# A change to a kernel

A Trainium2 kernel in raw Bass. Each change is traced through the code before it is run; then its result is given, and at the end why.

## The inputs

From the reference program:

~~~python
kernel_name = 'mk_seq_postln_d1_jaxref_r8_d9f477'
~~~

The reference program's inputs, by name, type and shape:

~~~text
L0_attn_u: float32 [4, 1024, 256]
L0_attn_W_in: float32 [1288, 256]
L0_attn_conv_w: float32 [768, 1, 4]
L0_attn_conv_b: float32 [768]
L0_attn_dt_bias: float32 [8]
L0_attn_A_log: float32 [8]
L0_attn_D: float32 [8]
L0_attn_norm_w: float32 [512]
L0_attn_W_out: float32 [256, 512]
L0_ffn_gate_w: float32 [16, 256]
L0_ffn_sgate_w: float32 [1, 256]
L0_ffn_w13: float32 [16, 352, 256]
L0_ffn_w2: float32 [16, 256, 176]
L0_ffn_shared_gate_up_w: float32 [1408, 256]
L0_ffn_shared_down_w: float32 [256, 704]
~~~

## The kernel

This version passes the check below. Parts that the changes do not touch are left out, as marked.

~~~python
from contextlib import ExitStack
import concourse.bass as bass
from concourse import mybir
F32 = mybir.dt.float32
F32R = mybir.dt.float32r
I32 = mybir.dt.int32
U32 = mybir.dt.uint32
ALU = mybir.AluOpType
ACT = mybir.ActivationFunctionType
AX = mybir.AxisListType
P = 128
DM = 256
KD = DM // P
DI = 512
KI = DI // P
NS = 128
NH = 8
HD = DI // NH
CONV = DI + 2 * NS
NG = CONV // P
# ... lines 21 to 33 stand in the diff
NSL = 704 // FI
REGION = NC * P + P
TILES = NC * TOPK + NE
RING = 8
YROW = DM + 2 * TOPK
# ... lines 39 to 44 left out
def met(count):
    return START + count
def primed(count):
    return 16 + count
def prime(pool, kept, sems):
    for j, s in enumerate(sems):
        pool.dma_start(kept.spare[j:j + 1, :], kept.padrow[0:1, 0:1]).then_inc(s, 16)
def start(nc, sems):
    with nc.Block() as block:
        @block.sync
        def _(sp):
            for s in sems:
                sp.sem_inc(s, START)
class Steps:
    def __init__(self, eng, sem, base=0):
        self.eng, self.sem, self.base, self.n = eng, sem, base, 0
    def done(self, ins, apart=False):
        self.n += 1
        ins.then_inc(self.sem, 1)
        self.eng.wait_ge(self.sem, self.base + self.n)
        if apart:
            waits_end(self.eng)
# ... lines 67 to 73 left out
def bc(ap, where, shape):
    return ap.unsqueeze(where).to_broadcast(shape)
def build(nc, uT, u, w_in, conv_w, conv_b, dt_bias, a_log, d_skip, norm_w, w_out, gate, up, down, out):
    with ExitStack() as whole:
        def keep(name, shape, dt=F32):
            return whole.enter_context(nc.sbuf_tensor(name, shape, dt))
        kept = Kept(
# ... lines 81 to 91 left out
            banks=[whole.enter_context(nc.psum_tensor(f"bank{i}", [P, 512], F32)) for i in range(8)],
# ... lines 93 to 96 left out
def mamba(nc, kept, uT, u, w_in, conv_w, conv_b, dt_bias, a_log, d_skip, norm_w, w_out, gate, up, down):
    ident, ones, half, place = kept.ident, kept.ones, kept.half, kept.place
    PA, PX, PG, PD, PY, PO = kept.banks[0:2], kept.banks[2], kept.banks[3], kept.banks[4:6], kept.banks[6], kept.banks[7]
    with ExitStack() as ctx:
        def sb(name, shape, dt=F32):
            return ctx.enter_context(nc.sbuf_tensor(name, shape, dt))
        looped = []
        def sem(name):
            looped.append(once(name))
# ... lines 106 to 115 stand in the diff
        dtb = sb("dtb", [P, NH])
        ah = sb("ah", [P, NH])
        dsk = sb("dsk", [P, NH])
# ... lines 119 to 137 stand in the diff
        xs = sb("xs", [P, DI])
        xD = sb("xD", [P, DI])
# ... lines 140 to 146 stand in the diff
        state = sb("state", [P, DI])
        ss = sb("ss", [P, 1])
        msq = sb("msq", [P, 1])
        rms = sb("rms", [P, 1])
        res = sb("res", [P, DM])
        bst = sb("bst", [P, 6])
        mv = sb("mv", [P, 2])
        vare = sb("vare", [P, 1])
# ... lines 155 to 161 stand in the diff
        topi = sb("topi", [P, 8], U32)
        chf = sb("chf", [P, TOPK])
# ... lines 164 to 176 left out
        gs = sb("gs", [P, 2, FI])
        hb = sb("hb", [P, 2, FI])
        hT = sb("hT", [HF, 2, 2, P])
# ... lines 180 to 185 stand in the diff
        acc_out = [sem("acc_out0"), sem("acc_out1")]
        padded = once("padded_end")
        pa_made = sem("pa_made")
# ... lines 189 to 194 left out
        dA_ready = sem("dA_ready")
# ... lines 196 to 203 left out
        dAw_ready = sem("dAw_ready")
        diff_made = sem("diff_made")
# ... lines 206 to 209 left out
        z_made = sem("z_made")
# ... lines 211 to 216 left out
        yg_ready = sem("yg_ready")
# ... lines 218 to 222 left out
        res_ready = sem("res_ready")
        var_ready = sem("var_ready")
# ... lines 225 to 231 stand in the diff
        mask_ready = sem("mask_ready")
        rank_made = sem("rank_made")
# ... lines 234 to 238 left out
        hT_ready = sem("hT_ready")
        dn_made = sem("dn_made")
# ... lines 241 to 250 stand in the diff
            return slice(c * w, c * w + w)
        def heads(ap):
            return ap.rearrange("p (h d) -> p h d", h=NH)
        def over(ap):
            return bc(ap, 2, [P, NH, HD])
        def uses(more):
# ... lines 257 to 271 left out
        def bank_of(key, more):
            return PA[plans[more].index(key) % 2]
        def wait_pa(pe, b, key, more):
# ... lines 275 to 285 left out
            turn(BATCH - 1, False)
        start(nc, looped)
# ... lines 288 to 298 stand in the diff
                    for c in range(CH + 1):
                        if c < CH:
                            sp.wait_ge(res_ready, met(b * CH + max(c - 1, 0)))
                            sp.dma_start(ut[:, c % 2], u[bass.ds(b * SEQ + c * P, P), :]).then_inc(u_in[c % 2], 16)
                        if more and c in (QB - 1, CH - 1):
                            k = c // QB
                            sp.wait_ge(z_made, met(b * CH + c + 1))
                            sp.dma_start(uTb[:, k], uT[:, :, bass.ds((b + 1) * SEQ + k * BLK, BLK)]).then_inc(uT_in[k], 16)
                        if c:
                            sp.wait_ge(acc_ready, met(b * CH + c))
# ... lines 309 to 311 left out
                sp.dma_start(kept.x_rows[NE * REGION:NE * REGION + P, :], kept.padrow[:]).then_inc(padded, 16)
                for j in range(2):
                    sp.wait_ge(acc_out[j], met(NC // 2 * 16))
                sp.wait_ge(padded, 16)
            @block.gpsimd
            def _(pool):
                pool.memset(ident[:], 0.0).then_inc(pool_own, 1)
                pool.memset(incl[:], 1.0).then_inc(pool_own, 1)
                pool.memset(later[:], 1.0).then_inc(pool_own, 1)
# ... lines 321 to 330 left out
                pool.memset(kept.padrow[:, DM + TOPK:DM + 2 * TOPK], -1.0).then_inc(consts, 1)
# ... lines 332 to 337 left out
                pool.affine_select(out=later[:], in_=later[:], compare_op=ALU.is_ge, fill=0.0, base=-1,
# ... lines 339 to 342 left out
                pool.wait_ge(loaded, 16 * LOADS)
                prime(pool, kept, scattered)
# ... lines 345 to 352 stand in the diff
                        if c < CH:
# ... lines 354 to 356 left out
                            pool.tensor_tensor(heads(xs[:]), heads(xtok[:, c % 2]), over(din[:, at(c, NH)]),
# ... lines 358 to 360 left out
                            else:
                                pool.wait_ge(yg_ready, met(b * CH))
# ... lines 363 to 366 left out
                        if 0 < c < CH:
                            pool.wait_ge(y1_ready, met(b * (CH - 1) + c))
                            pool.wait_ge(yg_ready, met(b * CH + c))
                            pool.tensor_tensor(y2[:], y1[:], xD[:], ALU.add).then_inc(y2_ready, 1)
# ... lines 371 to 385 left out
                    if more:
# ... lines 387 to 390 left out
            def _(pe):
# ... lines 392 to 408 stand in the diff
                    pe.wait_ge(dA_ready, met(b + 1))
                    for j, m in enumerate((incl, later, ones)):
                        mm = pe.matmul(PX[:, at(1 + j, CH * NH)], m[:], dA[:], start=True, stop=True)
                    mm.then_inc(sums_made, 1)
                def turn(b, more):
# ... lines 414 to 428 stand in the diff
                        pe.wait_ge(hT_ready, met(n))
                        for j in range(2):
                            mm = pe.transpose(PG[0:HF, DM + j * P:DM + (j + 1) * P], hb[:, s % 2, at(j, HF)], ident[:])
                        mm.then_inc(hT_made, 1)
                    def slice_down(c, s):
                        pe.wait_ge(hT_ready, met((b * CH + c) * NSL + s + 1))
                        if s == 0:
                            pe.wait_ge(acc_ready, met(b * CH + c))
                        for j in range(2):
                            mm = pe.matmul(PO[:, 0:DM], hT[:, s % 2, j], sdn[:, s, j],
                                           start=s == 0 and j == 0, stop=s == NSL - 1 and j == 1)
                        if s == NSL - 1:
                            mm.then_inc(dn_made, 1)
                    def rank(c):
                        pe.wait_ge(mask_ready, met(b * CH + c + 1))
                        pe.matmul(PY[:, RANK:RANK + NE], before[:], mask[:], start=True, stop=True)
                        pe.matmul(PY[:, TOT:TOT + NE], ones[:], mask[:], start=True, stop=True).then_inc(rank_made, 1)
                    for c in range(CH + 1):
                        n = b * CH + c
                        k, q = c // QB, c % QB
                        if c < CH:
                            pe.wait_ge(xc_ready, met((b * 2 + k + 1) * NG))
                            pe.wait_ge(ygT_ready, met(n))
                            pe.wait_ge(dec_ready, met(b + 1))
                            for j in range(KI):
                                mm = pe.transpose(PX[:, at(j)], xc[:, k, j, at(q)], ident[:])
                            mm.then_inc(xT_made, 1)
                            pe.wait_ge(hT_ready, met((b * CH + max(c - 1, 0)) * NSL))
                            pe.wait_ge(gm_ready, met(n))
# ... lines 458 to 470 stand in the diff
                            project_turn(0, NG - 1)
                        if c:
                            pe.wait_ge(x1_ready, met(n))
                            for d in range(KD):
                                mm = pe.transpose(PY[:, DM + d * P:DM + (d + 1) * P], x1[:, (c - 1) % 2, at(d)], ident[:])
                            mm.then_inc(x1T_made, 1)
                        if more and c == CH:
# ... lines 478 to 491 stand in the diff
                        if c < CH:
                            if c:
                                pe.wait_ge(E_ready, met(2 * n + 1))
                                pe.matmul(PD[0][:], xc[:, k, GC, at(q)], state[:], start=True, stop=True).then_inc(inter_made, 1)
                            pe.wait_ge(rank_read, met(n))
                            for h in range(NH):
                                if h % 4 == 0:
                                    pe.wait_ge(M_ready, met(2 * n + 1 + h // 4))
                                mm = pe.matmul(PY[:, at(h, HD)], M[:, h], xtok[:, c % 2, at(h, HD)],
                                               start=True, stop=True)
                            mm.then_inc(y_made, 1)
                            pe.wait_ge(xs_ready, met(n + 1))
                            pe.wait_ge(btok_ready, met(n + 1))
                            pe.matmul(PD[1][:], btok[:, c % 2], xs[:], start=True, stop=True).then_inc(st_made, 1)
# ... lines 506 to 513 left out
                        if c < CH:
                            pe.wait_ge(yg_ready, met(n + 1))
                            for j in range(KI):
                                mm = pe.transpose(PX[:, at(j)], yg[:, at(j)], ident[:])
                            mm.then_inc(ygT_made, 1)
# ... lines 519 to 521 left out
                        if c < CH:
                            pe.wait_ge(ygT_ready, met(n + 1))
                            for j in range(KI):
                                mm = pe.matmul(PY[:, 0:DM], ygT[:, at(j)], wout[:, j], start=j == 0, stop=j == KI - 1)
                            mm.then_inc(o_made, 1)
# ... lines 527 to 529 left out
                        if c < QB - 1:
                            project_turn(1, 2 * c)
                            project_turn(1, 2 * c + 1)
                        if more and QB <= c < CH:
                            project_turn(0, c - QB)
# ... lines 535 to 540 stand in the diff
                    project(PA[g % 2], 0, g)
                sum_decays(0)
                turns(pe, turn)
# ... lines 544 to 550 stand in the diff
                    if k == 0:
                        act.copy(raw[:, 1, g, 0:HALO], bank[:, BLK - HALO:BLK])
                    act.copy(raw[:, k, g, HALO:HALO + BLK], bank[:]).then_inc(raw_in, 1)
                def conv_silu(b, k, g):
                    act.wait_ge(conv_made, met((b * 2 + k) * NG + g + 1))
# ... lines 556 to 559 left out
                def decays(b):
                    act.wait_ge(sums_made, met(b + 1))
                    act.activation(dec[:].rearrange("p a n -> p (a n)"), PX[:, CH * NH:4 * CH * NH], ACT.Exp).then_inc(dec_ready, 1)
                def turn(b, more):
# ... lines 564 to 568 left out
                    def slice_silu(c, s):
                        act.wait_ge(pa_made, met(made(("up", c, s))))
                        act.wait_ge(h_ready, met(b * CH * NSL + max(c * NSL + s - 1, 0)))
                        act.activation(gs[:, s % 2], bank_of(("up", c, s), more)[:, 0:FI], ACT.Silu).then_inc(gs_ready, 1)
                    def slice_copy(c, s):
# ... lines 574 to 577 left out
                        act.copy(hT[:, s % 2].rearrange("p j t -> p (j t)"), PG[0:HF, DM:2 * DM]).then_inc(hT_ready, 1)
                    for c in range(CH + 1):
                        n = b * CH + c
                        if c < CH:
                            act.wait_ge(xT_made, met(n + 1))
                            act.wait_ge(y_made, met(b * CH + max(c - 1, 0)))
                            act.wait_ge(yg_ready, met(b * CH + max(c - 1, 0)))
                            act.copy(xtok[:, c % 2], PX[:]).then_inc(xtok_ready, 1)
# ... lines 586 to 588 left out
                            act.copy(btok[:, c % 2], PG[:, P:2 * P]).then_inc(btok_ready, 1)
                            act.wait_ge(M_ready, met(2 * n))
                            for j in range(2):
                                act.wait_ge(diff_made, met(2 * n + j + 1))
                                act.activation(E[:, 4 * j:4 * j + 4].rearrange("p h t -> p (h t)"), PD[j][:],
                                               ACT.Exp).then_inc(E_ready, 1)
                        if more and c == CH:
                            dt_exponent(b + 1)
                            raw_turn(0, NG - 2)
                            raw_turn(0, NG - 1)
# ... lines 599 to 605 stand in the diff
                            act.activation(ex[:], lg[:, 0:NE], ACT.Exp, bias=negm[:], accum_out=ez[:])
                            act.activation(e4[:], top[:, 0:TOPK], ACT.Exp, bias=negm[:])
                            act.activation(eg[:], lg[:, NE:NE + 1], ACT.Exp, scale=-1.0).then_inc(rex_ready, 1)
                        if c < CH:
# ... lines 610 to 615 stand in the diff
                            slice_copy(c - 1, 0)
                            slice_silu(c - 1, 2)
                            slice_copy(c - 1, 1)
                            slice_silu(c - 1, 3)
                        if c < CH:
                            act.wait_ge(ygT_made, met(n + 1))
                            act.wait_ge(o_made, met(n))
                            act.copy(ygT[:], PX[:]).then_inc(ygT_ready, 1)
                        if c:
                            slice_copy(c - 1, 2)
                        if c < CH:
                            act.wait_ge(yg_ready, met(n + 1))
                            act.wait_ge(rms_ready, met(n))
                            act.activation(ysq[:], yg[:], ACT.Square, accum_out=ss[:]).then_inc(ss_ready, 1)
# ... lines 630 to 634 left out
                        if more and c > QB:
                            conv_silu(b + 1, 0, c - QB - 1)
                        if c < QB - 1:
                            raw_turn(1, 2 * c)
                            raw_turn(1, 2 * c + 1)
                        if more and QB <= c < CH:
                            raw_turn(0, c - QB)
# ... lines 642 to 647 stand in the diff
                for g in range(NG):
                    conv_silu(0, 0, g)
                decays(0)
# ... lines 651 to 659 stand in the diff
                    w = dve.tensor_scalar(wout[:, j], wout[:, j], nw[:, j:j + 1], None, ALU.mult)
                w.then_inc(setup, 1)
# ... lines 662 to 664 left out
                for j in range(2):
                    w = dve.tensor_scalar(x1[:, j, YROW:ODD], tok_p[:], float(TOPK), float((j - 2) * P * TOPK), ALU.mult, ALU.add)
                w.then_inc(setup, 1)
                dve.wait_ge(setup, 5)
                def conv(own, b, k, g):
                    dve.wait_ge(raw_in, met((b * 2 + k) * NG + g + 1))
# ... lines 671 to 690 left out
                def softplus(own, b):
                    dve.wait_ge(dt_exp, met(b + 1))
                    own.done(dve.tensor_scalar(t0, e, 2.0, None, ALU.add))
# ... lines 694 to 696 left out
                    own.done(dve.tensor_scalar(pl, r2, 1.0 / 17, None, ALU.mult))
                    for odd in (15, 13, 11, 9, 7, 5, 3):
# ... lines 699 to 713 stand in the diff
                        own.done(dve.tensor_copy(lg[:], PY[:, 0:NE + 1]), apart=True)
                        own.done(dve.max(top[:], lg[:, 0:NE]))
# ... lines 716 to 718 left out
                        dve.tensor_copy(x1[:, c % 2, DM + TOPK:DM + 2 * TOPK], chf[:])
                        own.done(dve.tensor_tensor(oh[:], bc(kept.iota_e[:], 1, [P, TOPK, NE]),
                                                   bc(chf[:], 2, [P, TOPK, NE]), ALU.is_equal))
                        dve.tensor_reduce(mask[:], oh[:].rearrange("p k e -> p e k"), AX.X, ALU.add).then_inc(mask_ready, 1)
# ... lines 723 to 728 left out
                    def give_slots(c):
# ... lines 730 to 733 left out
                        dve.tensor_tensor(place[:], PY[:, TOT:TOT + NE], place[:], ALU.add).then_inc(rank_read, 1)
# ... lines 735 to 737 left out
                    def hidden(c, s):
                        n = (b * CH + c) * NSL + s
                        dve.wait_ge(gs_ready, met(n + 1))
                        dve.wait_ge(hT_made, met(b * CH * NSL + max(c * NSL + s - 1, 0)))
                        dve.tensor_tensor(hb[:, s % 2], gs[:, s % 2], bank_of(("up", c, s), more)[:, FI:2 * FI],
                                          ALU.mult).then_inc(h_ready, 1)
                    for c in range(CH + 1):
                        n = b * CH + c
                        if c < CH:
                            dve.wait_ge(g_made, met(n + 1))
                            dve.tensor_tensor(gm[:], PG[:, 0:P], incl[:], ALU.mult).then_inc(gm_ready, 1)
# ... lines 749 to 760 stand in the diff
                            conv(own, b + 1, 0, c - QB - 1)
                        if c:
                            route(c - 1)
                            weigh(c - 1)
# ... lines 765 to 770 stand in the diff
                                              ALU.mult).then_inc(y1_ready, 1)
                        if c:
                            hidden(c - 1, 0)
                            hidden(c - 1, 1)
# ... lines 775 to 785 stand in the diff
                                dve.wait_ge(st_made, met(n + 1))
                                dve.tensor_tensor(state[:], PD[1][:], state[:], ALU.add).then_inc(state_ready, 1)
                            else:
                                dve.wait_ge(st_made, met(n + 1))
                                dve.tensor_copy(state[:], PD[1][:]).then_inc(state_ready, 1)
# ... lines 791 to 803 left out
                        if c < CH:
# ... lines 805 to 807 left out
                            dve.scalar_tensor_tensor(res[:], PY[:, 0:DM], rms[:], ut[:, c % 2], ALU.mult,
                                                     ALU.add).then_inc(res_ready, 1)
# ... lines 810 to 812 left out
                            dve.tensor_scalar(vare[:], mv[:, 1:2], EPS, None, ALU.add).then_inc(var_ready, 1)
# ... lines 814 to 817 left out
                            own.done(dve.tensor_scalar(x1[:, c % 2, YROW:ODD], x1[:, c % 2, YROW:ODD],
                                                       float(2 * P * TOPK), None, ALU.add))
                        if c:
                            dve.wait_ge(dn_made, met(n))
                            dve.wait_ge(x1_ready, met(n))
                            dve.wait_ge(acc_out[(c - 1) % 2], met((b * (CH // 2) + (c - 1) // 2) * 16))
                            dve.scalar_tensor_tensor(acc[:, (c - 1) % 2], PO[:, 0:DM], sg[:, 1:2], x1[:, (c - 1) % 2, 0:DM],
# ... lines 825 to 837 stand in the diff
def experts(nc, kept, up, down):
    pX, pU, pH, pO = (kept.banks[2 * j:2 * j + 2] for j in range(4))
    with ExitStack() as ctx:
        def sb(name, shape, dt=F32):
            return ctx.enter_context(nc.sbuf_tensor(name, shape, dt))
        def sem(name):
            return ctx.enter_context(nc.semaphore(name))
        UP, DOWN = KD * 2 * FI, 2 * DM
        STAGE = 3
        W = UP + DOWN
        we = sb("we", [P, 2, NE * W], F32R)
        raw = sb("raw_e", [P, STAGE, W])
# ... lines 850 to 908 left out
        with nc.Block() as block:
            @block.sync
            def _(sp):
                for e in range(NE):
                    if e >= STAGE:
                        sp.wait_ge(lo13_ready, e - STAGE + 1)
                        sp.wait_ge(lo2_ready, e - STAGE + 1)
                    sp.dma_start(raw[:, e % STAGE, 0:UP], up[:, e].rearrange("p k n -> p (k n)")).then_inc(raw_in[e % STAGE], 16)
# ... lines 917 to 930 left out
            def _(pool):
# ... lines 932 to 937 left out
                for e in range(NE):
                    pool.wait_ge(raw_in[e % STAGE], (e // STAGE + 1) * 32)
                    pool.wait_ge(hi2_ready, e + 1)
                    hi, lo, whole = split2(e)
# ... lines 942 to 952 left out
            def _(pe):
# ... lines 954 to 958 left out
                def product(out, x, rows, at_col, width, lo_ready, t):
                    def term(j, a, b, **flags):
                        return pe.matmul(out, x[:, a, j * P:(j + 1) * P], we[0:rows, b, bass.ds(at_col + j * width, width)], **flags)
                    for j in range(2):
                        term(j, 0, 0, start=j == 0, stop=False)
                        term(j, 0, 1, start=False, stop=False)
                    pe.wait_ge(lo_ready, t + 1)
                    term(0, 1, 0, start=False, stop=False)
                    return term(1, 1, 0, start=False, stop=True)
                def turn_rows(t, k, turn):
                    pe.wait_ge(x_in[k], turn * 16 + 16)
                    for d in range(KD):
                        mm = pe.transpose(pX[k % 2][:, d * P:(d + 1) * P], xr[:, k, d * P:(d + 1) * P], kept.ident[:])
# ... lines 972 to 975 left out
                def turn_hidden(t, k):
                    pe.wait_ge(h_ready, t + 1)
                    for j in range(2):
                        mm = pe.transpose(pH[k % 2][0:HF, j * P:(j + 1) * P], hb[:, k % 2, j * HF:(j + 1) * HF], kept.ident[:])
# ... lines 980 to 986 left out
                at = {}
# ... lines 988 to 995 left out
                def steps(turn, last):
                    at = {0: columns_of(RING * turn)}
# ... lines 998 to 1013 left out
                at = steps(TILES // RING - 1, True)
# ... lines 1015 to 1018 left out
            def _(act):
# ... lines 1020 to 1027 left out
                def gate(t, k):
# ... lines 1029 to 1063 left out
            def _(dve):
# ... lines 1065 to 1067 left out
                def lo_weights(experts_of):
                    for e in experts_of:
                        dve.wait_ge(raw_in[e % STAGE], (e // STAGE + 1) * 32)
                        dve.wait_ge(hi13_ready, e + 1)
                        hi, lo, whole = split13(e)
# ... lines 1073 to 1135 left out
def combine(nc, kept, out):
    TB = 4
    NB = NC // TB
    with ExitStack() as ctx:
        def sb(name, shape, dt=F32):
            return ctx.enter_context(nc.sbuf_tensor(name, shape, dt))
        def sem(name):
            return ctx.enter_context(nc.semaphore(name))
# ... lines 1144 to 1167 left out
        with nc.Block() as block:
            @block.sync
            def _(sp):
                for i in range(NB):
# ... lines 1172 to 1175 left out
                    sp.dma_start(xb[:, i % IN], block_rows(kept.base, i, 1)).then_inc(xb_in[i % IN], 16)
                for j in range(2):
                    sp.wait_ge(written[j], NB // 2 * 16)
            @block.vector
            def _(dve):
                def add_four(i):
                    y = ys[:, i % IN]
                    dve.wait_ge(ys_in[i % IN], (i // IN + 1) * 16)
                    dve.tensor_tensor(y[:, :, 0:2], y[:, :, 0:2], y[:, :, 2:4], ALU.add).then_inc(pairs_ready, 1)
                    dve.wait_ge(pairs_ready, i + 1)
                    dve.tensor_tensor(y[:, :, 0], y[:, :, 0], y[:, :, 1], ALU.add).then_inc(four_ready, 1)
                def stats(i):
# ... lines 1188 to 1196 left out
                    dve.tensor_scalar(vare[:, i % 2], mv[:, i % 2, :, 1], EPS, None, ALU.add).then_inc(var_ready, 1)
# ... lines 1198 to 1211 left out
            def _(pool):
                for i in range(NB):
# ... lines 1214 to 1217 left out
                    pool.tensor_tensor(sm[:, i % 2], ys[:, i % IN, :, 0], xb[:, i % IN], ALU.add).then_inc(sum_ready, 1)
# ... lines 1219 to 1233 left out
def kernel(**inputs):
# ... lines 1235 to 1238 left out
    def halves(w, p):
        return w.T.reshape(w.shape[1] // p, p, w.shape[0]).transpose(1, 0, 2)
# ... lines 1241 to 1246 left out
    laid = {
        "uT": halves(u, P),
        "u": u,
        "w_in": halves(a["L0_attn_W_in"], P),
        "conv_w": a["L0_attn_conv_w"].reshape(NG, P, TAPS).transpose(1, 0, 2),
        "conv_b": a["L0_attn_conv_b"].reshape(NG, P).T,
        "dt_bias": np.broadcast_to(a["L0_attn_dt_bias"], (P, NH)),
        "a_log": np.broadcast_to(a["L0_attn_A_log"], (P, NH)),
# ... lines 1255 to 1261 stand in the diff
    nc = bacc.Bacc("TRN2", target_bir_lowering=False, num_devices=1)
    arrays = {f"in_{k}": np.ascontiguousarray(v) for k, v in laid.items()}
    args = [nc.dram_tensor(k, v.shape, F32, kind="ExternalInput").ap() for k, v in arrays.items()]
    out = nc.dram_tensor("out_dram", (tokens, DM), F32, kind="ExternalOutput").ap()
# ... lines 1266 to 1268 left out
~~~

## The check

Each version is built for the chip and then run in the instruction-level simulator with its race detector on. The run must end, and the outputs must be finite and agree with the reference within bounds. A version can fail by a data race, a semaphore race, a deadlock, NaN or inf, wrong values, a read of memory that it has not written, or a refusal by the build. The simulator fills memory that was never written with NaN and refuses most reads of bytes that still belong to an earlier tile.

## Change 1, to the kernel above

~~~diff
--- before.py
+++ after.py
@@ -21,13 +21,15 @@
 GB, GC = KI, KI + 1
 TAPS = 4
 HALO = TAPS - 1
-PROJ = 2 * DI + 2 * NS + NH
+WIDE = 2 * DI + 2 * NS
+PROJ = WIDE + NH
 BATCH, SEQ = 4, 1024
 CH = SEQ // P
 NC = BATCH * CH
 BLK = 512
 QB = BLK // P
 NE = 16
+GATES = NE + 2
 TOPK = 4
 FI = 176
 HF = FI // 2
@@ -106,10 +108,12 @@
             return looped[-1]
         def once(name):
             return ctx.enter_context(nc.semaphore(name))
-        win = sb("win", [P, KD, PROJ])
+        win = sb("win", [P, 2, KD, WIDE], F32R)
+        wdt = sb("wdt", [P, KD, NH])
         wout = sb("wout", [P, KI, DM])
-        gw = sb("gw", [P, KD, NE + 1])
-        sup = sb("sup", [P, NSL, KD, 2 * FI])
+        gw = sb("gw", [P, 2, KD, GATES], F32R)
+        graw = sb("graw", [P, KD, GATES])
+        sup = sb("sup", [P, 2, NSL, KD, 2 * FI], F32R)
         sdn = sb("sdn", [HF, NSL, 2, DM])
         cw = sb("cw", [P, NG, TAPS])
         cb = sb("cb", [P, NG])
@@ -119,19 +123,22 @@
         nw = sb("nw", [P, KI])
         incl = sb("incl", [P, P])
         later = sb("later", [P, P])
+        laterr = sb("laterr", [P, P], F32R)
         before = sb("before", [P, P])
         uTb = sb("uTb", [P, 2, KD, BLK])
+        us = sb("us", [P, 2, 2, KD, BLK], F32R)
         ut = sb("ut", [P, 2, DM])
         raw = sb("raw", [P, 2, NG, HALO + BLK])
         xc = sb("xc", [P, 2, NG, BLK])
         dtw = sb("dtw", [P, 8, CH * NH])
         dts = sb("dts", [P, CH * NH])
         dA = sb("dA", [P, CH * NH])
+        dAs = sb("dAs", [P, 2, CH * NH], F32R)
         dec = sb("dec", [P, 3, CH * NH])
         din = sb("din", [P, CH * NH])
         xtok = sb("xtok", [P, 2, DI])
         btok = sb("btok", [P, 2, NS])
-        dAw = sb("dAw", [P, NH, P])
+        dAw = sb("dAw", [P, 2, NH, P], F32R)
         gm = sb("gm", [P, P])
         E = sb("E", [P, NH, P])
         M = sb("M", [P, NH, P])
@@ -140,7 +147,6 @@
         zs = sb("zs", [P, DI])
         y1 = sb("y1", [P, DI])
         y2 = sb("y2", [P, DI])
-        y3 = sb("y3", [P, DI])
         yg = sb("yg", [P, DI])
         ysq = sb("ysq", [P, DI])
         ygT = sb("ygT", [P, DI])
@@ -155,7 +161,7 @@
         rstd = sb("rstd", [P, 1])
         x1 = sb("x1", [P, 2, XW])
         acc = sb("acc", [P, 2, DM])
-        x1T = sb("x1T", [P, 2, KD, P])
+        x1T = sb("x1T", [P, 2, 2, KD, P], F32R)
         tok_p = sb("tok_p", [P, 1])
         lg = sb("lg", [P, NE + 1])
         top = sb("top", [P, 8])
@@ -180,6 +186,8 @@
         loaded = once("loaded")
         consts = once("consts")
         setup = once("setup")
+        whi_ready = once("whi_ready")
+        wlo_ready = once("wlo_ready")
         uT_in = [sem("uT_in0"), sem("uT_in1")]
         u_in = [sem("u_in0"), sem("u_in1")]
         scattered = [once("scattered0"), once("scattered1")]
@@ -225,7 +233,10 @@
         std_ready = sem("std_ready")
         x1_ready = sem("x1_ready")
         x1T_made = sem("x1T_made")
-        x1T_ready = sem("x1T_ready")
+        x1hi_ready = sem("x1hi_ready")
+        x1lo_ready = sem("x1lo_ready")
+        uhi_ready = sem("uhi_ready")
+        ulo_ready = sem("ulo_ready")
         lg_made = sem("lg_made")
         lg_ready = sem("lg_ready")
         rex_ready = sem("rex_ready")
@@ -241,10 +252,15 @@
         acc_ready = sem("acc_ready")
         dve_own = once("dve_own")
         pool_own = once("pool_own")
+        stage = raw[:].rearrange("p a g n -> p (a g n)")
+        win_raw = stage[:, 0:KD * PROJ]
+        sup_raw = stage[:, KD * PROJ:KD * PROJ + NSL * KD * 2 * FI]
+        parted = ((win, win_raw.rearrange("p (k n) -> p k n", k=KD)[:, :, 0:WIDE]),
+                  (sup, sup_raw.rearrange("p (s k n) -> p s k n", s=NSL, k=KD)), (gw, graw[:]))
         LOADS = 14
         CONSTS = 11
-        DVE_BASE = 1 + 15 + NG * (TAPS - 1)
-        DVE_TURN = 15 + 2 * NG * (TAPS - 1) + CH * (11 + 3) + CH + CH - 1
+        DVE_BASE = 2 + 17 + NG * (TAPS - 1)
+        DVE_TURN = 17 + 2 * NG * (TAPS - 1) + CH * (11 + 3) + CH + CH - 1
         POOL_BASE = 5
         POOL_TURN = CH + CH - 1
         def at(c, w=P):
@@ -288,11 +304,13 @@
         with nc.Block() as block:
             @block.sync
             def _(sp):
-                for t, src in ((win, w_in), (cw, conv_w), (cb, conv_b), (dtb, dt_bias), (ah, a_log),
-                               (dsk, d_skip), (nw, norm_w), (wout, w_out), (gw, gate), (sdn, down[:, NE:])):
+                sp.dma_start(win_raw, w_in.rearrange("p k n -> p (k n)")).then_inc(loaded, 16)
+                for t, src in ((cw, conv_w), (cb, conv_b), (dtb, dt_bias), (ah, a_log),
+                               (dsk, d_skip), (nw, norm_w), (wout, w_out), (graw, gate), (sdn, down[:, NE:])):
                     sp.dma_start(t[:], src).then_inc(loaded, 16)
                 for s in range(NSL):
-                    sp.dma_start(sup[:, s], up[:, NE + s]).then_inc(loaded, 16)
+                    n = KD * 2 * FI
+                    sp.dma_start(sup_raw[:, s * n:(s + 1) * n], up[:, NE + s].rearrange("p k n -> p (k n)")).then_inc(loaded, 16)
                 for k in range(2):
                     sp.dma_start(uTb[:, k], uT[:, :, k * BLK:(k + 1) * BLK]).then_inc(uT_in[k], 16)
                 def turn(b, more):
@@ -345,8 +363,9 @@
                 def spread(b, c):
                     pool.wait_ge(dA_ready, met(b + 1))
                     pool.wait_ge(diff_made, met((b * CH + c) * 2))
-                    pool.tensor_tensor(dAw[:], bc(incl[:], 1, [P, NH, P]),
-                                       bc(dA[:, at(c, NH)], 2, [P, NH, P]), ALU.mult).then_inc(dAw_ready, 1)
+                    for part in range(2):
+                        pool.tensor_tensor(dAw[:, part], bc(incl[:], 1, [P, NH, P]),
+                                           bc(dAs[:, part, at(c, NH)], 2, [P, NH, P]), ALU.mult).then_inc(dAw_ready, 1)
                 def turn(b, more):
                     own = Steps(pool, pool_own, POOL_BASE + b * POOL_TURN)
                     for c in range(CH + 1):
@@ -392,17 +411,26 @@
                 pe.wait_ge(consts, CONSTS)
                 pe.wait_ge(loaded, 16 * LOADS)
                 pe.wait_ge(setup, 5)
+                pe.wait_ge(wlo_ready, len(parted) + 1)
+                def product(out, left, right, lo_ready=None):
+                    for d in range(KD):
+                        for a in range(2):
+                            pe.matmul(out, left(0, d), right(a, d), start=d == 0 and a == 0, stop=False)
+                    if lo_ready is not None:
+                        pe.wait_ge(*lo_ready)
+                    for d in range(KD):
+                        mm = pe.matmul(out, left(1, d), right(0, d), start=False, stop=d == KD - 1)
+                    return mm
                 def project(bank, k, g):
-                    for d in range(KD):
-                        mm = pe.matmul(bank[:], win[:, d, at(NG - 2 + g)], uTb[:, k, d, :], start=d == 0, stop=d == KD - 1)
-                    mm.then_inc(pa_made, 1)
+                    product(bank[:], lambda a, d: win[:, a, d, at(NG - 2 + g)],
+                            lambda a, d: us[:, k, a, d, :]).then_inc(pa_made, 1)
                 def project_dt(b):
                     pe.wait_ge(uT_in[0], met(b * 16 + 16))
                     pe.wait_ge(uT_in[1], met(b * 16 + 16))
                     pe.wait_ge(ygT_ready, met(b * CH))
                     for c in range(CH):
                         for d in range(KD):
-                            mm = pe.matmul(PX[:, at(c, NH)], uTb[:, c // QB, d, at(c % QB)], win[:, d, PROJ - NH:PROJ],
+                            mm = pe.matmul(PX[:, at(c, NH)], uTb[:, c // QB, d, at(c % QB)], wdt[:, d],
                                            start=d == 0, stop=d == KD - 1)
                     mm.then_inc(dt_proj, 1)
                 def sum_decays(b):
@@ -414,15 +442,12 @@
                     def project_turn(k, g):
                         key = ("raw", k, g)
                         wait_pa(pe, b, key, more)
-                        if k == 0:
-                            pe.wait_ge(uT_in[0], met(b * 16 + 32))
+                        pe.wait_ge(ulo_ready, met(b * 2 + (2 if k else 3)))
                         project(bank_of(key, more), k, g)
                     def slice_up(c, s):
                         wait_pa(pe, b, ("up", c, s), more)
-                        for d in range(KD):
-                            mm = pe.matmul(bank_of(("up", c, s), more)[:, 0:2 * FI], x1T[:, c % 2, d], sup[:, s, d],
-                                           start=d == 0, stop=d == KD - 1)
-                        mm.then_inc(pa_made, 1)
+                        product(bank_of(("up", c, s), more)[:, 0:2 * FI], lambda a, d: x1T[:, c % 2, a, d],
+                                lambda a, d: sup[:, a, s, d]).then_inc(pa_made, 1)
                     def slice_turn(c, s):
                         n = (b * CH + c) * NSL + s
                         pe.wait_ge(h_ready, met(n + 1))
@@ -458,13 +483,15 @@
                             pe.transpose(PG[:, P:2 * P], xc[:, k, GB, at(q)], ident[:])
                             pe.matmul(PG[:, 0:P], xc[:, k, GB, at(q)], xc[:, k, GC, at(q)],
                                       start=True, stop=True).then_inc(g_made, 1)
-                            pe.wait_ge(dAw_ready, met(n + 1))
+                            pe.wait_ge(dAw_ready, met(2 * n + 2))
                             if c:
                                 pe.wait_ge(y1_ready, met(b * (CH - 1) + c - 1))
                             pe.wait_ge(state_ready, met(n))
                             for j in range(2):
-                                pe.matmul(PD[j][:], later[:], dAw[:, 4 * j:4 * j + 4],
-                                          start=True, stop=True).then_inc(diff_made, 1)
+                                for part in range(2):
+                                    mm = pe.matmul(PD[j][:], laterr[:], dAw[:, part, 4 * j:4 * j + 4],
+                                                   start=part == 0, stop=part == 1)
+                                mm.then_inc(diff_made, 1)
                         if more and c == CH:
                             project_dt(b + 1)
                             project_turn(0, NG - 2)
@@ -478,14 +505,13 @@
                             sum_decays(b + 1)
                         if c < CH:
                             pe.wait_ge(xtok_ready, met(n + 1))
-                            for d in range(KD):
-                                mm = pe.matmul(PX[:], uTb[:, k, d, at(q)], win[:, d, 0:DI], start=d == 0, stop=d == KD - 1)
-                            mm.then_inc(z_made, 1)
-                        if c:
-                            pe.wait_ge(x1T_ready, met(n))
-                            for d in range(KD):
-                                mm = pe.matmul(PY[:, 0:NE + 1], x1T[:, (c - 1) % 2, d], gw[:, d], start=d == 0, stop=d == KD - 1)
-                            mm.then_inc(lg_made, 1)
+                            pe.wait_ge(ulo_ready, met(b * 2 + k + 1))
+                            product(PX[:], lambda a, d: us[:, k, a, d, at(q)],
+                                    lambda a, d: win[:, a, d, 0:DI]).then_inc(z_made, 1)
+                        if c:
+                            pe.wait_ge(x1hi_ready, met(n))
+                            product(PY[:, 0:GATES], lambda a, d: x1T[:, (c - 1) % 2, a, d], lambda a, d: gw[:, a, d],
+                                    (x1lo_ready, met(n))).then_inc(lg_made, 1)
                             slice_up(c - 1, 0)
                             slice_up(c - 1, 1)
                             rank(c - 1)
@@ -535,6 +561,7 @@
                         if c:
                             slice_down(c - 1, 3)
                 project_dt(0)
+                pe.wait_ge(ulo_ready, met(1))
                 for g in range(NG):
                     if g >= 2:
                         pe.wait_ge(raw_in, met(g - 1))
@@ -544,7 +571,13 @@
             @block.scalar
             def _(act):
                 act.wait_ge(loaded, 16 * LOADS)
+                for part, whole in parted:
+                    act.copy(part[:, 0], whole).then_inc(whi_ready, 1)
                 act.activation(E[:, 0, 0:NH], ah[:], ACT.Exp).then_inc(setup, 1)
+                act.wait_ge(dve_own, 2)
+                def u_hi(b, k):
+                    act.wait_ge(uT_in[k], met(b * 16 + 16))
+                    act.copy(us[:, k, 0], uTb[:, k]).then_inc(uhi_ready, 1)
                 def raw_copy(bank, b, k, g, made):
                     act.wait_ge(pa_made, met(made))
                     act.wait_ge(conv_made, met(b * 2 * NG + k * NG))
@@ -599,7 +632,7 @@
                         if c:
                             act.wait_ge(x1T_made, met(n))
                             act.wait_ge(dn_made, met(b * CH + max(c - 2, 0)))
-                            act.copy(x1T[:, (c - 1) % 2].rearrange("p k t -> p (k t)"), PY[:, DM:2 * DM]).then_inc(x1T_ready, 1)
+                            act.copy(x1T[:, (c - 1) % 2, 0].rearrange("p k t -> p (k t)"), PY[:, DM:2 * DM]).then_inc(x1hi_ready, 1)
                             if more and c == CH:
                                 decays(b + 1)
                             act.wait_ge(lg_ready, met(n))
@@ -610,6 +643,9 @@
                             act.wait_ge(z_made, met(n + 1))
                             act.wait_ge(yg_ready, met(n))
                             act.activation(zs[:], PX[:], ACT.Silu).then_inc(zs_ready, 1)
+                        if more and c in (QB, CH):
+                            act.wait_ge(z_made, met(b * CH + c))
+                            u_hi(b + 1, c // QB - 1)
                         if c:
                             slice_silu(c - 1, 0)
                             slice_silu(c - 1, 1)
@@ -642,6 +678,8 @@
                         if more and c == CH:
                             conv_silu(b + 1, 0, NG - 2)
                             conv_silu(b + 1, 0, NG - 1)
+                u_hi(0, 0)
+                u_hi(0, 1)
                 dt_exponent(0)
                 for g in range(NG):
                     raw_copy(PA[g % 2], 0, 0, g, g + 1)
@@ -651,9 +689,17 @@
                 turns(act, turn)
             @block.vector
             def _(dve):
-                dve.memset(raw[:, 0, :, 0:HALO], 0.0).then_inc(dve_own, 1)
                 dve.wait_ge(loaded, 16 * LOADS)
                 dve.wait_ge(consts, CONSTS)
+                for j, (part, whole) in enumerate(parted):
+                    dve.wait_ge(whi_ready, j + 1)
+                    dve.tensor_tensor(part[:, 1], whole, part[:, 0], ALU.subtract).then_inc(wlo_ready, 1)
+                dve.tensor_copy(laterr[:], later[:]).then_inc(wlo_ready, 1)
+                dve.tensor_copy(wdt[:], win_raw.rearrange("p (k n) -> p k n", k=KD)[:, :, WIDE:PROJ]).then_inc(dve_own, 1)
+                dve.wait_ge(dve_own, 1)
+                dve.wait_ge(wlo_ready, len(parted) + 1)
+                dve.memset(raw[:, 0, :, 0:HALO], 0.0).then_inc(dve_own, 1)
+                dve.wait_ge(dve_own, 2)
                 dve.wait_ge(setup, 1)
                 dve.tensor_scalar(ah[:], E[:, 0, 0:NH], -1.0, None, ALU.mult).then_inc(setup, 1)
                 for j in range(KI):
@@ -699,15 +745,24 @@
                         own.done(dve.scalar_tensor_tensor(pl, pl, 1.0 / odd, r2, ALU.add, ALU.mult))
                     own.done(dve.scalar_tensor_tensor(pl, pl, 1.0, r, ALU.add, ALU.mult))
                     own.done(dve.scalar_tensor_tensor(dts[:], pl, 2.0, m0, ALU.mult, ALU.add))
-                    dve.tensor_tensor(dA[:].rearrange("p (c h) -> p c h", c=CH),
-                                      dts[:].rearrange("p (c h) -> p c h", c=CH),
-                                      bc(ah[:], 1, [P, CH, NH]), ALU.mult).then_inc(dA_ready, 1)
+                    own.done(dve.tensor_tensor(dA[:].rearrange("p (c h) -> p c h", c=CH),
+                                               dts[:].rearrange("p (c h) -> p c h", c=CH),
+                                               bc(ah[:], 1, [P, CH, NH]), ALU.mult))
+                    own.done(dve.tensor_copy(dAs[:, 0], dA[:]))
+                    dve.tensor_tensor(dAs[:, 1], dA[:], dAs[:, 0], ALU.subtract).then_inc(dA_ready, 1)
+                def u_lo(b, k):
+                    dve.wait_ge(uhi_ready, met(b * 2 + k + 1))
+                    dve.tensor_tensor(us[:, k, 1], uTb[:, k], us[:, k, 0], ALU.subtract).then_inc(ulo_ready, 1)
                 def weigh_inputs(b):
                     dve.wait_ge(dec_ready, met(b + 1))
                     dve.wait_ge(xs_ready, met(b * CH))
                     dve.tensor_tensor(din[:], dec[:, 1], dts[:], ALU.mult).then_inc(din_ready, 1)
                 def turn(b, more):
                     own = Steps(dve, dve_own, DVE_BASE + b * DVE_TURN)
+                    def x1_lo(c):
+                        dve.wait_ge(x1hi_ready, met(b * CH + c + 1))
+                        dve.tensor_tensor(x1T[:, c % 2, 1].rearrange("p k t -> p (k t)"), PY[:, DM:2 * DM],
+                                          x1T[:, c % 2, 0].rearrange("p k t -> p (k t)"), ALU.subtract).then_inc(x1lo_ready, 1)
                     def route(c):
                         dve.wait_ge(lg_made, met(b * CH + c + 1))
                         dve.wait_ge(rex_ready, met(b * CH + c))
@@ -749,12 +804,16 @@
                             dve.wait_ge(gm_ready, met(n + 1))
                             dve.wait_ge(y_made, met(n))
                             for h in range(NH):
+                                if h == 4 and c:
+                                    x1_lo(c - 1)
                                 if h % 4 == 0:
                                     dve.wait_ge(E_ready, met(2 * n + 1 + h // 4))
                                 ins = dve.scalar_tensor_tensor(M[:, h], E[:, h], dts[:, c * NH + h:c * NH + h + 1], gm[:],
                                                                ALU.mult, ALU.mult)
                                 if h % 4 == 3:
                                     ins.then_inc(M_ready, 1)
+                        if c == CH:
+                            x1_lo(c - 1)
                         if more and c == CH:
                             dt_values(own, b + 1)
                             softplus(own, b + 1)
@@ -765,6 +824,8 @@
                             give_slots(c - 1)
                         if more and c == CH:
                             weigh_inputs(b + 1)
+                        if more and c in (QB, CH):
+                            u_lo(b + 1, c // QB - 1)
                         if 0 < c < CH:
                             dve.wait_ge(inter_made, met(b * (CH - 1) + c))
                             dve.tensor_tensor(heads(y1[:]), heads(PD[0][:]), over(dec[:, 0, at(c, NH)]),
@@ -775,11 +836,11 @@
                         if c < CH:
                             dve.wait_ge(y_made, met(n + 1))
                             dve.wait_ge(y2_ready, met(n + 1))
-                            own.done(dve.tensor_tensor(y3[:], PY[:], y2[:], ALU.add))
+                            own.done(dve.tensor_tensor(y1[:], PY[:], y2[:], ALU.add))
                             dve.wait_ge(zs_ready, met(n + 1))
                             dve.wait_ge(ygT_made, met(n))
                             dve.wait_ge(ss_ready, met(n))
-                            dve.tensor_tensor(yg[:], y3[:], zs[:], ALU.mult).then_inc(yg_ready, 1)
+                            dve.tensor_tensor(yg[:], y1[:], zs[:], ALU.mult).then_inc(yg_ready, 1)
                             if c:
                                 dve.wait_ge(state_ready, met(n))
                                 own.done(dve.tensor_tensor(heads(state[:]), heads(state[:]), over(dec[:, 2, at(c, NH)]), ALU.mult))
@@ -825,13 +886,15 @@
                                                      ALU.mult, ALU.add).then_inc(acc_ready, 1)
                     if more:
                         assert own.n == DVE_TURN, own.n
-                front = Steps(dve, dve_own, 1)
+                front = Steps(dve, dve_own, 2)
+                u_lo(0, 0)
+                u_lo(0, 1)
                 dt_values(front, 0)
                 softplus(front, 0)
                 for g in range(NG):
                     conv(front, 0, 0, g)
                 weigh_inputs(0)
-                assert 1 + front.n == DVE_BASE, front.n
+                assert 2 + front.n == DVE_BASE, front.n
                 turns(dve, turn)
                 dve.wait_ge(scattered[0], primed(NC // 2 * TOPK * 16))
                 dve.wait_ge(scattered[1], primed(NC // 2 * TOPK * 16))
@@ -1255,7 +1318,7 @@
         "d_skip": np.broadcast_to(a["L0_attn_D"], (P, NH)),
         "norm_w": a["L0_attn_norm_w"].reshape(KI, P).T,
         "w_out": halves(a["L0_attn_W_out"], P),
-        "gate": halves(np.concatenate([a["L0_ffn_gate_w"], a["L0_ffn_sgate_w"]]), P),
+        "gate": halves(np.concatenate([a["L0_ffn_gate_w"], a["L0_ffn_sgate_w"], np.zeros((GATES - NE - 1, DM), np.float32)]), P),
         "up": np.stack([halves(w, P) for w in ups], axis=1),
         "down": np.stack([halves(w, HF) for w in downs], axis=1),
     }
~~~

### Trace

1. The diff in order.
 - Constants: `WIDE` = 1280, `PROJ` = 1288, `GATES` = 18.
 - Tensors: `win`, `gw`, `sup`, `dAw`, `x1T` gain a hi/lo axis in F32R. `wdt`, `graw`, `laterr`, `us`, `dAs` are new; `y3` goes.
 - Semaphores: `whi_ready`, `wlo_ready`, `x1hi_ready`, `x1lo_ready`, `uhi_ready`, `ulo_ready`; `x1T_ready` goes.
 - Staging: `win_raw` and `sup_raw` lie inside `raw`. `DVE_BASE` and `DVE_TURN` change.
 - SP: loads go to the staging views.
 - Pool: `spread` makes two products, over `dAs`.
 - PE: `product` has six matmuls. It serves `project`, z (bank `PX`), the gate logits (bank `PY`) and `slice_up` (banks `PA`). The `diff` matmuls become pairs in `PD`.
 - ACT: weight hi copies, `u_hi`, and the x1T hi copy out of `PY`.
 - DVE: weight lo parts, `wdt`, `laterr`, `u_lo`, `x1_lo` (reads `PY`), `dAs`; `y1` is reused for `y3`.
 - Host: `gate` gets one zero row.

2. Staging bounds. `NG` = 768/128 = 6, so `raw` holds 2·6·515 = 6180 elements per partition. `win_raw` takes 2·1288 = 2576 and `sup_raw` takes 4·2·352 = 2816, which makes 5392. It fits. The loads number 1 + 9 + 4 = 14 = `LOADS`.

3. Is the staging overwritten too soon? The `raw` memset on DVE follows waits on `dve_own` 1 (`wdt` copied) and on `wlo_ready` 4 (three lo parts and `laterr`). Each lo part waited on `whi_ready`, so the ACT reads are over too. ACT waits `dve_own` 2 before any `raw_copy`. This closes.

4. Counters. Softplus gains two `own.done` calls (dA and dAs hi), which is 15 to 17. The front base is 2 because of the `wdt` and memset increments. `Steps(dve, dve_own, 2)` and `DVE_BASE = 2 + 17 + ...` agree. The `spread` increments are 2 per chunk, and PE waits `met(2 * n + 2)`.

5. Space. The printed tensors sum to about 193,000 bytes per partition; the Trainium skill's SBUF page leaves about 208 KiB, or 212,992 bytes. The `kept` tensors are partly left out, so the total cannot be formed exactly; the printed part leaves nearly 20 KB.

6. Gate width. `halves` of an 18-row matrix gives [128, 2, 18], as does `graw`. The logits now fill `PY[:, 0:18]`, but `lg` reads 17 columns. Might column 17 hit `RANK`? The rank matmuls wait on `mask_ready`, after the `lg` copy, and write with `start=True`. Harmless.

7. `us` reuse. `u_hi(b+1, 0)` runs at c = 4 after `z_made` met(b·8+4), so z for chunks 0 to 3 has read `us[:, 0]`. The second half goes at c = 8 after `z_made` met(b·8+8); `project_turn(1, ...)` ran at c = 0, 1, 2, earlier on PE, and matmuls complete in program order. The refill of `uTb` waits on `z_made`, and z waited on `ulo_ready`, so ACT and DVE have read it. `project_dt` stands earlier on PE. This closes.

8. `y1` reuse. Pool reads `y1` into `y2`, and DVE waits `y2_ready` met(n+1) before writing `y1[:]`. The multiplication by `zs` follows `own.done`. The next chunk's `y1` write follows on DVE behind later completion waits. No fault appears.

9. The gate product and `x1_lo`, at b = 0, c = 1, n = 1. ACT runs `act.copy(x1T[:, ..., 0]..., PY[:, DM:2 * DM]).then_inc(x1hi_ready, 1)`. Two engines then wait for the same increment:
 - PE: `pe.wait_ge(x1hi_ready, met(n))`, then `product(PY[:, 0:GATES], ...)`. Its first loop issues four matmuls (d = 0, 1; a = 0, 1) into `PY` before `pe.wait_ge(*lo_ready)`.
 - DVE: `x1_lo(0)` waits `x1hi_ready` met(1), then reads `PY[:, DM:2 * DM]` and increments `x1lo_ready`.
 Columns 0–17 and 256–511 are disjoint, yet both lie in `kept.banks[6]`, across all four quadrants.

10. Does anything else order them? Before the product PE waits on `xtok_ready` and `ulo_ready`, neither of which follows `x1_lo(0)`. The first edge from `x1_lo` that PE awaits is `x1lo_ready`, after four writes have been issued. In the other direction, `lg_made` comes only after the last matmul, and DVE awaits it later, in `route`. So the four writes and the DVE read are unordered.

11. Does the bank matter when the columns differ? The Trainium skill's PSUM page says that TensorE writing while VectorE reads one bank and quadrant raises `PSUM_COLLISION` even at disjoint columns, and that guarding is by bank × quadrant. The printed code respects this elsewhere: PE waits on `hT_ready` before `PG[:, P:2 * P]`, although the hT data lie in columns `DM:2 * DM` of `PG`. The removed form had one reader of the transposed x1 in `PY`, ACT, finished before the logits began.

12. Is the overlap realistic? At h = 4 DVE has only four M products behind it, while ACT must finish both E exponentials and the x1T copy. PE has six z matmuls to run in that time. Both tend to stand near the same semaphore, so the overlap is likely in time as well as permitted.

13. The last trip, c = 8 with `more`. DVE calls `x1_lo(7)` before `dt_values(own, b + 1)`, and `x1_lo` needs `x1hi_ready` met(8). ACT at c == CH runs `dt_exponent(b + 1)` first and the x1T copy afterwards. Does `dt_exponent` need `dt_values`? Its body and its wait are left out. The printed shapes suggest that it does: `dtb` is [P, NH], varying along the free dim, whereas an ACTIVATE bias is one value per partition. That would be a cycle, DVE waiting for ACT and ACT for DVE, at the end of turn 0. Since the wait itself is unseen, this stays a strong second finding.

14. Remaining places. PE's `project_turn(0, ...)` waits `ulo_ready` met(b·2+3), which `u_lo(b+1, 0)` supplies at c = 4 after ACT's `u_hi`; no cycle there. The `diff` pairs each own a bank and open with `start=part == 0`. F32R operands are paired with F32R in every `product`. `project_dt` pairs F32 `uTb` with F32 `wdt`.

15. Weighing. The unordered access in bank `PY` is met at chunk 1 of the first batch, and no printed wait separates it. The probable cycle at c = 8 comes later in the same turn. The forecast is a race by PSUM bank between the gate matmuls on PE and `x1_lo` on DVE, with a deadlock as the alternative should the bank conflict go unreported.

Verdict before the run: it fails with a data race (chance of passing: 6 in 100).

### Result

The version failed with a data race.

~~~text
PsumBankConflict: PSUM bank conflict (core 0): PE WRITE(bank6) and the earlier DVE READ(bank6) both use PSUM bank 6, partitions 0-31, and nothing orders them: the earlier instruction is DVE instruction #87 and engine PE is only synchronized with DVE instructions through #82.
Prior Instruction I-5049 : DVE TensorTensor wait:S[x1hi_ready]>=R[DVE_tmp_4959] out=[dt.float32r@x1T_set+256:[[1024, 128], [1, 256]]] in=[dt.float32@bank6_set+256:[[512, 128], [1, 256]], dt.float32r@x1T_set:[[1024, 128], [1, 256]]] op=AluOpType.subtract  update:S[x1lo_ready]++1
Current Instruction I-1201 :  PE Matmult wait:S[x1hi_ready]>=R[PE_tmp_1095] out=[dt.float32@bank6_set:[[512, 128], [1, 18]]] in=[dt.float32r@gw_set:[[72, 128], [1, 18]], dt.float32r@x1T_set:[[1024, 128], [1, 128]]] start_tensor_calc=True stop_tensor_calc=False tile_size=(128, 128) tile_position=(0, 0) 
~~~

## Trying a fix

Steps 9 to 11 hold: Matmult I-1201 writes columns 0 to 17 of bank6 on `x1hi_ready` alone, while TensorTensor I-5049, DVE #87, reads columns from 256; PE is synchronized with DVE only through #82. The gate product needs `x1lo_ready` before its first matmul. Step 13's likely cycle is mended too.

~~~diff
--- before.py
+++ after.py
@@ -510,7 +510,7 @@
                                     lambda a, d: win[:, a, d, 0:DI]).then_inc(z_made, 1)
                         if c:
-                            pe.wait_ge(x1hi_ready, met(n))
-                            product(PY[:, 0:GATES], lambda a, d: x1T[:, (c - 1) % 2, a, d], lambda a, d: gw[:, a, d],
-                                    (x1lo_ready, met(n))).then_inc(lg_made, 1)
+                            pe.wait_ge(x1lo_ready, met(n))
+                            product(PY[:, 0:GATES], lambda a, d: x1T[:, (c - 1) % 2, a, d],
+                                    lambda a, d: gw[:, a, d]).then_inc(lg_made, 1)
                             slice_up(c - 1, 0)
                             slice_up(c - 1, 1)
@@ -813,6 +813,4 @@
                                 if h % 4 == 3:
                                     ins.then_inc(M_ready, 1)
-                        if c == CH:
-                            x1_lo(c - 1)
                         if more and c == CH:
                             dt_values(own, b + 1)
@@ -820,4 +818,6 @@
                             conv(own, b + 1, 0, c - QB - 1)
                         if c:
+                            if c == CH:
+                                x1_lo(c - 1)
                             route(c - 1)
                             weigh(c - 1)
~~~

`x1lo_ready` follows both bank reads, since `x1_lo` itself waits for `x1hi_ready`. PE already awaited it inside the product, so the earlier wait adds no dependence on later work. At c == CH the lo part now follows `dt_values` and `softplus`, just before `route`, which needs the logits anyway. No count or space changes. The remaining risk is a hidden fault in left-out lines or a later bank access, since the first run stopped early. Chance of passing: 84 in 100.

The patched version passed the check.

The pass confirms that waiting on `x1lo_ready` before the first gate matmul orders it after the DVE read; the patched version was not run on a chip. This cures the fault and gives up the overlap of the first four matmuls with that read, which the bank rule forbids anyway. Every call of `product` now takes the default `lo_ready=None`, so the branch with the wait inside it is unused. The move of `x1_lo` to just before `route` rests on left-out lines, and no run tested it alone.

## Why change 1 failed

The rule goes by bank and 32-partition quadrant, not by column; it stands on the Trainium skill's PSUM page. Before the change, `x1T_ready` was attached to the only instruction that read the transposed x1 out of `PY`, and PE awaited it before the logits. On a chip, an overlap would end in status 1004, mostly with wrong data for the colliding reader, disjoint columns included.

The trace in hindsight. The right cause was reached. Step 9 decided it, with steps 10 and 11; step 10 names `xtok_ready` and `ulo_ready` beside the wait of step 9, and none of the three follows `x1_lo`. Step 12, on timing, is a guess; the checker needed only the missing order. Step 13 rests on the left-out body of `dt_exponent`. The patched version no longer has the order that it suspects, which fits the suspicion without proving it, since the first run stopped before c == 8. Step 5 could not include the left-out `kept` tensors, but the run got past the build.

To carry over. When an operand is split into hi and lo parts and a second engine now reads the PSUM source for the lo part, check that matmuls into any column of that bank and quadrant are ordered against that read too, by its own semaphore or by another wait that implies the order, and not merely against the read for the hi part.
